# A change to a kernel

A Trainium2 kernel in raw Bass. Each change is traced through the code before it is run; then its result is given, and at the end why.

## The inputs

From the reference program:

~~~python
kernel_name = 'mk_seq_preln_d1_jaxref_r4_6215c9'
~~~

The reference program's inputs, by name, type and shape:

~~~text
L0_attn_x: float32 [8, 1024, 256]
L0_attn_in_proj_w: float32 [1024, 256]
L0_attn_conv_w: float32 [512, 512, 4]
L0_attn_conv_b: float32 [512]
L0_attn_dt_w: float32 [512, 512]
L0_attn_dt_b: float32 [512]
L0_attn_A_log: float32 [512, 16]
L0_attn_D: float32 [512]
L0_attn_B_w: float32 [16, 512]
L0_attn_C_w: float32 [16, 512]
L0_attn_out_w: float32 [256, 512]
L0_ffn_gate_w: float32 [8, 256]
L0_ffn_w_gate: float32 [8, 256, 352]
L0_ffn_w_up: float32 [8, 256, 352]
L0_ffn_w_down: float32 [8, 352, 256]
L0_ffn_sw_gate: float32 [256, 352]
L0_ffn_sw_up: float32 [256, 352]
L0_ffn_sw_down: float32 [352, 256]
L0_ffn_shared_gate_w: float32 [1, 256]
~~~

## The kernel

This version passes the check below. Parts that the changes do not touch are left out, as marked.

~~~python
from contextlib import ExitStack
import concourse.bass as bass
from concourse import mybir
F32 = mybir.dt.float32
F32R = mybir.dt.float32r
I32 = mybir.dt.int32
U32 = mybir.dt.uint32
ALU = mybir.AluOpType
ACT = mybir.ActivationFunctionType
AX = mybir.AxisListType
BATCH, SEQ, DM = 8, 1024, 256
DI, NS, TAPS = 512, 16, 4
EXPERTS, HID = 8, 352
TOK = BATCH * SEQ
P = 128
TC = 256
CHUNKS = TOK // TC
PER_SEQ = SEQ // TC
NT = TC // P
KM = DM // P
KD = DI // P
FFNS = EXPERTS + 1
HB = 3
HROWS = [P, P, HID - 2 * P]
UNITS = HB
PICKS = 2
TILE = TC
CAP = TOK + TILE
TILES = TOK * PICKS // TILE + EXPERTS
XG_ROWS = EXPERTS * CAP + TILE
OUT_ROWS = TOK + TILE
HALO = TAPS - 1
# ... lines 33 to 40 stand in the diff
ID_COL, W_COL = DM, DM + 1
LN_EPS, STATE_EPS, DT_MIN, DT_MAX, CLIP = 1e-5, 1e-6, 1e-4, 1.0, 5.0
CLIP_EXP = 0.006737946999085467
EVACS, PROJ_USES, POST_USES = 8, 10, 6
HEAD = 1
class Chunk:
    def __init__(self, pair, par):
        self.pair, self.par = pair, par
        self.index = pair * 2 + par
    def plus(self, n):
        k = self.par + n
        return Chunk(self.pair + k // 2, k % 2)
    def fixed(self):
        return isinstance(self.index, int)
# ... lines 55 to 62 stand in the diff
    x_v = x.rearrange("(c k p) d -> c p k d", p=P, k=NT)
    out_v = out[0:TOK, :].rearrange("(c k p) d -> c p k d", p=P, k=NT)
    xg = nc.dram_tensor("x_by_expert", [XG_ROWS, ROW], F32, kind="Internal").ap()
    b_scratch = nc.dram_tensor("b_scratch", [2, NS, TC], F32, kind="Internal").ap()
    ctx = ExitStack()
    with ctx:
        def sb(name, shape, dt=F32):
            return ctx.enter_context(nc.sbuf_tensor(name, shape, dt))
        def sem(name):
            return ctx.enter_context(nc.semaphore(name))
        w_gu = sb("w_gu", [P, KM, 2 * HID])
        w_dn = sb("w_dn", [P, HB, DM])
# ... lines 75 to 85 left out
        neg_a = sb("neg_a", [P, KD, NS])
# ... lines 87 to 93 left out
        eps_col = sb("eps_col", [P, 1])
# ... lines 95 to 98 left out
        mask = sb("mask", [P, 1])
# ... lines 100 to 104 left out
        xnT = [sb(f"xnT{i}", [P, KM, HALO + TC], F32R) for i in range(2)]
        uT = sb("uT", [P, KD, TC])
        b_row = sb("b_row", [NS, TC])
        dtu = [sb(f"dtu{i}", [P, KD, TC]) for i in range(2)]
        zs = [sb(f"zs{i}", [P, NT, DI]) for i in range(2)]
# ... lines 110 to 119 stand in the diff
        x_res = sb("x_res", [P, NT, DM])
        x1 = [sb(f"x1_{i}", [P, NT, DM]) for i in range(2)]
# ... lines 122 to 126 left out
        xn2T = sb("xn2T", [P, KM, TC])
# ... lines 128 to 154 left out
        t_used = sb("t_used", [P, TILES])
        t_row = sb("t_row", [P, TILES])
# ... lines 157 to 163 stand in the diff
            views[name] = []
            for _ in range(2):
                views[name].append(late[:, at:at + k * n].rearrange("p (k n) -> p k n", k=k))
                at += k * n
        t_gu, t_dn, xt, xtT, yt = (views[name] for name, _, _ in parts)
        raw_z = late[:, KD * (TAPS * DI + DM):KD * (TAPS * DI + DM) + KM * DI].rearrange("p (k i) -> p k i", k=KM)
        raw_conv = late[:, 0:KD * TAPS * DI].rearrange("p (m t j) -> p m t j", m=KD, t=TAPS)
        raw_x = late[:, KD * TAPS * DI:KD * (TAPS * DI + DM)].rearrange("p (m i) -> p m i", m=KD)
        ids = [sb(f"ids{i}", [P, NT], U32) for i in range(2)]
        wts = [sb(f"wts{i}", [P, NT]) for i in range(2)]
# ... lines 174 to 180 stand in the diff
        dve_const = sem("dve_const")
        a_exp_done = sem("a_exp_done")
# ... lines 183 to 190 left out
        mask_done = sem("mask_done")
# ... lines 192 to 204 left out
        dtu_ready = sem("dtu_ready")
        da_ready = sem("da_ready")
# ... lines 207 to 213 stand in the diff
        aid_ready = sem("aid_ready")
        aid_added = sem("aid_added")
        y_ready = sem("y_ready")
        o_ready = sem("o_ready")
        o_free = sem("o_free")
# ... lines 219 to 241 left out
        up_ready = sem("up_ready")
        hg_ready = sem("hg_ready")
        h_ready = sem("h_ready")
        dn_ready = sem("dn_ready")
        mix_done = sem("mix_done")
        settled = sem("settled")
        pool_settled = sem("pool_settled")
        sp_settled = sem("sp_settled")
# ... lines 250 to 255 stand in the diff
            body.start()
            c0 = Chunk(0, 0)
            body(c0, None, c0.plus(1), c0.plus(2))
            with body.eng.Fori(0, (CHUNKS - 4) // 2) as i:
                for c in (Chunk(i, 1), Chunk(i, 1).plus(1)):
                    body(c, c.plus(-1), c.plus(1), c.plus(2))
# ... lines 262 to 273 left out
        def counted(t):
            return Chunk(t.pair + CHUNKS // 2, t.par)
# ... lines 276 to 280 left out
        def _(sp):
            def sp_wait(sem_, value):
                wait(sp, sem_, value)
                sp.sem_inc(sp_settled, 1)
            def load_x(c):
                sp_wait(pr_ready, c.plus(-2).index * PROJ_USES + 1)
# ... lines 287 to 290 left out
            def write_b(c):
                sp_wait(b_ready, c.index + 1)
                sp_wait(b_loaded[0], c.plus(-1).index * 32)
                sp_wait(b_loaded[1], c.plus(-1).index * 32)
                sp.dma_start(b_scratch[c.par, :, :], b_row[:, :]).then_inc(b_written, 16)
            def load_b(c, p):
                sp_wait(b_written, c.index * 16 + 16)
                sp_wait(v_mul, c.index * NS + NEAR * (p - 1))
                src = b_scratch[c.par, NEAR * p:NEAR * (p + 1), :].rearrange("n t -> (n t)") \
# ... lines 300 to 302 left out
            def store(c):
                sp_wait(mix_done, c.index + 1 + HEAD)
                sp.dma_start(out_v[c.index, :, :, :], x1[c.par][:, :, :]).then_inc(x1_stored[c.par], 16)
            class Body(Phases):
                eng = sp
                def start(self):
# ... lines 309 to 323 left out
                    sp.dma_start(w_gu[:, :, :], wgu[EXPERTS, :, :, :]).then_inc(w_early, 16)
                    sp.dma_start(w_dn[:, :, :], wd[EXPERTS, :, :, :]).then_inc(w_early, 16)
# ... lines 326 to 341 left out
                def before_tiles(self):
                    sp.wait_ge(tab_ready, 1)
                    for e in range(EXPERTS):
                        row = sp.value_load(tab_zero[0:1, e:e + 1], min_val=0, max_val=XG_ROWS - TILE)
                        sp.dma_start(xg_rows(row), zeros[:, :, :]).then_inc(zero_done, 16)
# ... lines 347 to 350 left out
                def load_tokens(self, t):
                    row = sp.value_load(tab[0:1, 1, bass.ds(t.index, 1)], min_val=0, max_val=XG_ROWS - TILE)
                    sp_wait(o_ready, POST_USES * CHUNKS + t.index - 1)
                    sp_wait(ids_ready, t.index - 1)
                    sp.dma_start(xt[t.par], xg_rows(row)).then_inc(xt_loaded[t.par], 16)
                def tile(self, t, last):
                    e = sp.value_load(tab[0:1, 0, bass.ds(t.index, 1)], min_val=0, max_val=EXPERTS)
                    sp_wait(gu_ready, (counted(t).index - 1) * UNITS)
# ... lines 359 to 362 left out
                    sp_wait(dn_ready, counted(t).index + HEAD)
# ... lines 364 to 371 left out
        def _(pe):
            mm = nc.tensor.matmul
            def transposes(bank, tiles):
                for n, tile in enumerate(tiles):
                    last = nc.tensor.transpose(bank[:, n * P:(n + 1) * P], tile, ident[:, :])
                return last
            def proj_norm(c):
                pe.wait_ge(xn_ready, c.index * NT + NT)
                wait(pe, evac, c.index * EVACS - 1)
# ... lines 381 to 411 left out
            def proj_z(c, k):
                pe.wait_ge(evac, c.index * EVACS + 5 + k)
                for n, (b, (x_part, w_part)) in enumerate((b, q) for b in range(KM) for q in PASSES):
                    last = mm(pr_bank[k][:, :], xnT[x_part][:, b, HALO + k * P:HALO + (k + 1) * P],
                              w_z[w_part][:, b, :], start=(n == 0), stop=(n == KM * len(PASSES) - 1))
                last.then_inc(pr_ready, 1)
            def proj_skip(c, k):
                pe.wait_ge(zs_done, c.index * NT + k + 1)
                for b in range(KD):
                    last = mm(pr_bank[k][:, b * P:(b + 1) * P], uT[:, b, k * P:(k + 1) * P], diag_d[:, b, :],
# ... lines 422 to 435 stand in the diff
                pe.wait_ge(o_free, c.index * POST_USES + 2 + HEAD)
                for k in range(NT):
                    for b in range(KD):
                        last = mm(o_bank[:, k * DM:(k + 1) * DM], yT[:, b, k * P:(k + 1) * P], w_out[:, b, :],
                                  start=(b == 0), stop=(b == KD - 1))
                last.then_inc(o_ready, 1)
            def post_norm(c):
                pe.wait_ge(xn2_ready, c.index * NT + NT)
                pe.wait_ge(o_free, c.index * POST_USES + 3 + HEAD)
                transposes(o_bank, [xn2[c.par][:, k, b * P:(b + 1) * P] for b in range(KM) for k in range(NT)]) \
                    .then_inc(o_ready, 1)
            def post_route(c):
                pe.wait_ge(o_free, c.index * POST_USES + 4 + HEAD)
# ... lines 449 to 453 left out
            def post_rank(c):
                pe.wait_ge(sel_ready, c.index + 1)
                for k in range(NT + 1):
                    for b in range(min(k + 1, NT)):
# ... lines 458 to 467 stand in the diff
                    for b in range(KM):
# ... lines 469 to 481 stand in the diff
            def tile_transpose(t):
                pe.wait_ge(xt_loaded[t.par], t.pair * 16 + 16)
                pe.wait_ge(o_free, CHUNKS * POST_USES + t.index + HEAD)
                transposes(o_bank, [xt[t.par][:, k, b * P:(b + 1) * P] for b in range(KM) for k in range(NT)]) \
# ... lines 486 to 497 left out
            class Body(Phases):
                eng = pe
                def start(self):
                    pe.sem_inc(dn_ready, 1 + HEAD)
# ... lines 502 to 508 left out
                    pe.wait_ge(comp_done, TAPS * KM + 1)
                    pe.wait_ge(low_done, TAPS * KM + 1)
# ... lines 511 to 517 left out
                def __call__(self, scan, post, proj, norm):
                    for slot in range(NS):
                        if slot == 0 and post:
                            state_transpose(post, NS - 1)
                        if slot > 0 and scan:
# ... lines 523 to 535 stand in the diff
                        if norm and slot == NS - 1:
# ... lines 537 to 577 stand in the diff
                wait(act, aid_added, c.index * len(AIDED) + i - 1)
                af(aid[i % 2][:, :], tr_bank[1][:, :], ACT.Copy, scale=c_tok[c.par][:, 1, n:n + 1]) \
# ... lines 580 to 582 left out
            def take_normed(c):
# ... lines 584 to 586 left out
                else:
                    tail = xnT[0][:, :, TC:TC + HALO]
                    if c.par == 0:
                        act.wait_ge(mask_done, c.pair)
                        af(xnT[0][:, :, 0:HALO], tail, ACT.Copy, scale=mask[:, 0:1]).then_inc(halo_done, 1)
                    else:
                        af(xnT[0][:, :, 0:HALO], tail, ACT.Copy).then_inc(halo_done, 1)
# ... lines 594 to 596 left out
            def project(c, slot):
                done = c.index * PROJ_USES
                if slot in (2, 4):
                    h = slot // 2 - 1
                    act.wait_ge(pr_ready, done + 2 + h)
                    for j in range(2):
                        b = 2 * h + j
                        last = af(uT[:, b, :], pr_bank[1 - h][:, j * TC:(j + 1) * TC], ACT.Identity,
                                  bias=vec[:, 0, b:b + 1])
                    last.then_inc(evac, 1)
                if slot == 7:
                    for h in range(2):
                        act.wait_ge(pr_ready, done + 4 + h)
                        for j in range(2):
                            b = 2 * h + j
                            last = af(dt[c.par][:, b, :], pr_bank[1 - h][:, j * TC:(j + 1) * TC], ACT.Sigmoid,
                                      bias=vec[:, 1, b:b + 1])
                        last.then_inc(evac, 1)
                if slot == 8:
                    act.wait_ge(pr_ready, done + 6)
                    wait(act, b_written, c.index * 16)
                    af(b_row[:, :], pr_bank[1][0:NS, 0:TC], ACT.Copy).then_inc(b_ready, 1)
                    af(c_tok[c.par][:, :, :], pr_bank[1][:, TC:TC + NT * NS].rearrange("p (k n) -> p k n", k=NT),
                       ACT.Copy).then_inc(evac, 1)
                if slot in (9, 10):
                    k = slot - 9
                    act.wait_ge(pr_ready, done + 7 + k)
                    wait(act, y_ready, c.index - 1)
                    af(zs[c.par][:, k, :], pr_bank[k][:, :], ACT.Tanh, scale=0.5).then_inc(zt_ready, 1)
                if slot in (14, 15):
                    k = slot - 14
                    act.wait_ge(pr_ready, done + 9 + k)
                    af(acc[c.par][:, k, :], pr_bank[k][:, :], ACT.Copy).then_inc(evac, 1)
            def finish(c, slot):
                if slot in (1, 2):
                    h = slot - 1
# ... lines 633 to 647 stand in the diff
                act.wait_ge(h_ready, c.index * UNITS + u + HEAD)
                af(up[0:rows, (c.par + u) % 2, :], bank[0:rows, TC:2 * TC], ACT.Copy).then_inc(up_ready, 1)
            class Body(Phases):
                eng = act
                def start(self):
                    act.sem_inc(up_ready, 1 + HEAD)
                    act.wait_ge(w_early, 16 * EARLY_LOADS)
                    af(a_exp[:, :, :], a_raw[:, :, :], ACT.Exp).then_inc(a_exp_done, 1)
                    for n in range(TAPS * KM):
                        act.wait_ge(comp_mm, n + 1)
                        af(w_conv[0][:, n // KM, n % KM, :], banks[n][:, :], ACT.Copy).then_inc(comp_done, 1)
                    af(w_z[0][:, :, :], raw_z, ACT.Copy).then_inc(comp_done, 1)
                    act.wait_ge(pool_const, 11)
                    act.wait_ge(dve_const, 3)
                    take_normed(Chunk(0, 0))
# ... lines 663 to 678 stand in the diff
                            finish(post, slot)
                        if proj:
# ... lines 681 to 687 stand in the diff
                    self.turned(Chunk(0, 0))
                def turned(self, t):
                    act.wait_ge(o_ready, CHUNKS * POST_USES + t.index + 1)
# ... lines 691 to 703 stand in the diff
                    act.wait_ge(dn_ready, counted(t).index + 2 + HEAD)
                    if not (t.fixed() and t.pair == 0):
# ... lines 706 to 712 stand in the diff
                    act.sem_inc(mix_done, 1)
            run(Body())
        @block.gpsimd
        def _(pool):
            def b_times_dtu(c, n):
                piece = n // NEAR
                if n == 0:
# ... lines 720 to 729 stand in the diff
                pool.wait_ge(aid_ready, c.index * len(AIDED) + i + 1)
                pool.wait_ge(taken[1], c.index * NS + n)
                wait(pool, aid_added, c.index * len(AIDED) + i)
                a = acc[c.par][:, 1, :]
                nc.gpsimd.tensor_tensor(out=a, in0=a, in1=aid[i % 2][:, :], op=ALU.add).then_inc(aid_added, 1)
# ... lines 735 to 746 left out
            def hidden(c, u):
                rows = HROWS[u]
                pool.wait_ge(hg_ready, c.index * UNITS + u + 2 + HEAD)
                pool.wait_ge(up_ready, c.index * UNITS + u + 2 + HEAD)
# ... lines 751 to 753 left out
            class Body(Phases):
                eng = pool
                def start(self):
                    pool.sem_inc(h_ready, 1 + HEAD)
# ... lines 758 to 761 left out
                    nc.gpsimd.memset(eps_col[:, :], STATE_EPS).then_inc(pool_const, 1)
                    nc.gpsimd.memset(halo_zero[:, :, :], 0.0).then_inc(pool_const, 1)
                    nc.gpsimd.memset(mask[:, :], 0.0).then_inc(pool_const, 1)
# ... lines 765 to 792 left out
                def __call__(self, scan, post, proj, norm):
                    for slot in range(NS):
                        n = slot + MUL_LEAD
                        if scan and n < NS:
                            b_times_dtu(scan, n)
                        if scan and proj and n >= NS:
# ... lines 799 to 812 stand in the diff
                def before_tiles(self):
# ... lines 814 to 824 left out
                def send(self, t):
                    pool.wait_ge(yt_ready, t.index + 1)
                    pool.wait_ge(ids_ready, t.index + 1)
                    if not (t.fixed() and t.index == 0):
                        last = t.plus(-1)
                        pool.wait_ge(sent[last.par], (last.pair + 1) * NT * 16)
                    pool.sem_inc(pool_settled, 1)
                    for k in range(NT):
                        nc.gpsimd.indirect_dma_start(
                            out=out[:, :], out_offset=bass.IndirectOffsetOnAxis(
                                ap=ids[t.par][:, k:k + 1], axis=0),
                            in_=yt[t.par][:, k, :], in_offset=None, compute_op=ALU.add).then_inc(sent[t.par], 16)
            run(Body())
        @block.vector
        def _(dve):
# ... lines 840 to 859 left out
            def normed(dst, src, mv, rstd, ready):
                for k in range(NT):
                    vec_e.tensor_scalar(out=dst[:, k, 0:DM], in0=src[:, k, :], scalar1=mv[:, k, 0:1],
                                        scalar2=rstd[:, k:k + 1], op0=ALU.subtract, op1=ALU.mult).then_inc(ready, 1)
            def norm_stats(c):
                dve.wait_ge(x_loaded[c.par], c.pair * 16 + 16)
# ... lines 866 to 869 left out
            def low_normed(c):
                if c.fixed() and c.index == 0:
                    vec_e.tensor_copy(xnT[1][:, :, 0:HALO], halo_zero[:, :, :])
                else:
                    tail = xnT[1][:, :, TC:TC + HALO]
                    if c.par == 0:
                        dve.wait_ge(mask_done, c.pair)
                        vec_e.tensor_scalar(out=xnT[1][:, :, 0:HALO], in0=tail, scalar1=mask[:, 0:1], scalar2=None,
                                            op0=ALU.mult).then_inc(halo_low, 1)
# ... lines 879 to 882 left out
                vec_e.tensor_tensor(out=xnT[1][:, :, HALO:HALO + TC],
                                    in0=pr_bank[0][:, :].rearrange("p (b t) -> p b t", b=KM),
                                    in1=xnT[0][:, :, HALO:HALO + TC], op=ALU.subtract).then_inc(xn_low, 1)
# ... lines 886 to 893 left out
            def proj_gate(c, k):
                dve.wait_ge(zt_ready, c.index * NT + k + 1)
                g = zs[c.par][:, k, :]
                vec_e.scalar_tensor_tensor(out=g, in0=g, scalar=1.0, in1=pr_bank[k][:, :], op0=ALU.add,
# ... lines 898 to 926 stand in the diff
                        continue
                    if n == 0:
                        dve.wait_ge(evac, c.index * EVACS + 8)
                    dve.wait_ge(tr_ready, c.index * NS * NT + NT * n + k + 1)
# ... lines 931 to 935 left out
                    vec_e.scalar_tensor_tensor(out=a, in0=tr_bank[k][:, :], scalar=c_tok[c.par][:, k, n:n + 1],
                                               in1=a, op0=ALU.mult, op1=ALU.add).then_inc(taken[k], 1)
            def post_gate(c):
# ... lines 939 to 942 left out
                vec_e.scalar_tensor_tensor(out=a, in0=a, scalar=0.5, in1=zs[c.par][:, :, :], op0=ALU.mult,
                                           op1=ALU.mult).then_inc(y_ready, 1)
# ... lines 945 to 951 stand in the diff
                    r = x1[c.par][:, :, :].rearrange("p k d -> p (k d)")
                    step.did(vec_e.tensor_tensor(out=r, in0=o_bank[:, :], in1=x_res[:, :, :]
                                                 .rearrange("p k d -> p (k d)"), op=ALU.add))
                    step.sync()
# ... lines 956 to 966 stand in the diff
                    dve.wait_ge(o_free, c.index * POST_USES + 5 + HEAD)
# ... lines 968 to 983 left out
                                                         op0=ALU.is_equal))
# ... lines 985 to 991 stand in the diff
                    step.did(vec_e.reciprocal(r_w[:, :, :], r_den[:, :, :]))
# ... lines 993 to 995 left out
                    step.did(vec_e.tensor_copy(w_sh[c.par][:, :], r_w[:, 1, :]))
# ... lines 997 to 1003 stand in the diff
                                                   in1=base[:, :], op=ALU.add)
                        step.did(last)
                    step.sync()
                    vec_e.tensor_tensor(out=base[:, :], in0=o_bank[:, NT * EXPERTS:(NT + 1) * EXPERTS],
                                        in1=base[:, :], op=ALU.add).then_inc(o_free, 1)
# ... lines 1009 to 1018 left out
                if slot == 15:
                    dve.wait_ge(scat_done[c.par], c.pair * PICKS * NT * 16 + 16 + NT * 16)
# ... lines 1021 to 1038 stand in the diff
            def tile_table():
                done = [0]
# ... lines 1041 to 1066 left out
            class Body(Phases):
                eng = dve
                def start(self):
                    dve.sem_inc(hg_ready, 1 + HEAD)
                    dve.sem_inc(o_free, HEAD)
                    dve.sem_inc(mix_done, HEAD)
# ... lines 1073 to 1085 left out
                    vec_e.tensor_scalar_mul(neg_a[:, :, :], a_exp[:, :, :], -1.0).then_inc(dve_const, 1)
# ... lines 1087 to 1096 left out
                    dve.wait_ge(comp_done, TAPS * KM + 1)
# ... lines 1098 to 1105 left out
                    proj_dt(Chunk(0, 0))
                    proj_gate(Chunk(0, 0), 0)
                    proj_gate(Chunk(0, 0), 1)
# ... lines 1109 to 1115 stand in the diff
                            scans(scan, slot, self.flag)
                        if slot == 0 and proj:
                            low_normed(proj)
                        if slot == 0 and post:
# ... lines 1120 to 1127 stand in the diff
                            proj_dt(proj)
                        if proj and slot in (12, 13):
                            proj_gate(proj, slot - 12)
                        if norm and slot == 2:
                            norm_stats(norm)
                        if norm and slot == 3:
# ... lines 1134 to 1140 stand in the diff
                    tile_table()
                def tile(self, t, last):
                    dve.wait_ge(xt_loaded[t.par], t.pair * 16 + 16)
                    if not (t.fixed() and t.pair == 0):
                        dve.wait_ge(sent[t.par], t.pair * NT * 16)
# ... lines 1146 to 1152 stand in the diff
    import numpy as np
    import concourse.bacc as bacc
# ... lines 1155 to 1158 left out
    def rows(a):
# ... lines 1160 to 1190 left out
~~~

## The check

Each version is built for the chip and then run in the instruction-level simulator with its race detector on. The run must end, and the outputs must be finite and agree with the reference within bounds. A version can fail by a data race, a semaphore race, a deadlock, NaN or inf, wrong values, a read of memory that it has not written, or a refusal by the build. The simulator fills memory that was never written with NaN and refuses most reads of bytes that still belong to an earlier tile. The race detector takes semaphore waits and drains, with what follows from them, as order. Queue order serves between TensorE's matmuls and transposes, except in the row-tile case below; on another engine it does not order a compute instruction's write after an earlier compute instruction's read, whatever the distance. It also counts as data races, when nothing orders them, two engines on one PSUM bank and 32-partition quadrant, reads included; two matmuls from different row tiles of one tiling mode into one bank and quadrant; and two Pool instructions in which different Q7 cores both read or both write the same 16 partitions, the cores being counted from each operand's start partition. A wait on an engine's compute instruction covers its earlier compute instructions. Most reads of SBUF or PSUM bytes last written under another tensor's name are refused, padding included.

## Change 1, to the kernel above

~~~diff
--- before.py
+++ after.py
@@ -33,8 +33,9 @@
 NEAR = 4
 PIECES = NS // NEAR
 THRING = 2 * HB
-RING = 4
-MUL_LEAD, DECAY_LEAD = 3, 2
+VRING = 8
+DA_BANKS = 3
+MUL_LEAD, EPS_LEAD = 5, 3
 PASSES = [(0, 0), (0, 1), (1, 0)]
 AIDED = range(12, 14)
 ROW = DM + 4
@@ -55,8 +56,8 @@
 def wait(eng, sem, value):
     if not isinstance(value, int) or value > 0:
         eng.wait_ge(sem, value)
-UNIT_SLOT = [9, 10, 11]
-DOWN_SLOT, MIX_SLOT = 13, 14
+UNIT_SLOT = [11, 12, 13]
+DOWN_SLOT, MIX_SLOT = 14, 15
 def units_of(slot):
     return [u for u in range(UNITS) if UNIT_SLOT[u] == slot]
 def build(nc, x, wx, wconv, wz, wdt, wbc, wout, conv_b, dt_b, d_skip, a_log, wgate, wgu, wd, out):
@@ -110,10 +111,9 @@
         c_tok = [sb(f"c_tok{i}", [P, NT, NS]) for i in range(2)]
         acc = [sb(f"acc{i}", [P, NT, DI]) for i in range(2)]
         b_all = [sb(f"b_all{i}", [P, NEAR, TC]) for i in range(2)]
-        room = sb("room", [P, 2 * RING + 2, KD, TC])
-        v = [room[:, i, :, :] for i in range(RING)]
-        da = [room[:, RING + i, :, :] for i in range(RING)]
-        dt = [room[:, 2 * RING + i, :, :] for i in range(2)]
+        room = sb("room", [P, VRING + 2, KD, TC])
+        v = [room[:, i, :, :] for i in range(VRING)]
+        dt = [room[:, VRING + i, :, :] for i in range(2)]
         aid = [sb(f"aid{i}", [P, DI]) for i in range(2)]
         carry = sb("carry", [P, NS, KD])
         yT = sb("yT", [P, KD, TC])
@@ -157,7 +157,7 @@
         tab = sb("tab", [P, 2, TILES], I32)
         tab_zero = sb("tab_zero", [P, EXPERTS], I32)
         parts = [("t_gu", KM, 2 * HID), ("t_dn", HB, DM), ("xt", NT, ROW), ("xtT", KM, TILE), ("yt", NT, DM)]
-        assert max(2 * sum(k * n for _, k, n in parts), KD * (TAPS * DI + DM) + KM * DI) <= (2 * RING + 2) * KD * TC
+        assert max(2 * sum(k * n for _, k, n in parts), KD * (TAPS * DI + DM) + KM * DI) <= (VRING + 2) * KD * TC
         late = room[:, :, :, :].rearrange("p r b t -> p (r b t)")
         views, at = {}, 0
         for name, k, n in parts:
@@ -174,7 +174,11 @@
         hid = sb("hid", [P, THRING, TC])
         up = sb("up", [P, 2, TC])
         banks = [ctx.enter_context(nc.psum_tensor(f"bank{i}", [P, 512], F32)) for i in range(8)]
-        tr_bank, gu_bank, pr_bank, o_bank, dn_bank = banks[0:2], banks[2:4], banks[4:6], banks[6], banks[7]
+        tr_bank, pr_bank, o_bank, da_bank = banks[0:2], banks[2:4], banks[4], banks[5:8]
+        def gu_bank(c, u, tiled):
+            return da_bank[(c.par + u) % 2] if tiled else o_bank
+        def dn_bank(tiled):
+            return da_bank[2] if tiled else o_bank
         w_early = sem("w_early")
         w_raw = sem("w_raw")
         pool_const = sem("pool_const")
@@ -207,7 +211,7 @@
         v_mul = sem("v_mul")
         v_ready = sem("v_ready")
         clip_done = sem("clip_done")
-        s_ready = sem("s_ready")
+        half_ready = sem("half_ready")
         carry_done = sem("carry_done")
         tr_ready = sem("tr_ready")
         taken = [sem(f"taken{i}") for i in range(NT)]
@@ -250,6 +254,10 @@
         NORM_STEPS = 2 * NT
         POST_STEPS = 1 + 2 * NT + (2 * NT + 1 + PICKS * NT) + 5 + (NT + 2) + 1
         EARLY_LOADS, RAW_LOADS = 11, 2
+        def da_slot(n, h):
+            return da_bank[(2 * n + h) % DA_BANKS]
+        def halves(c, n):
+            return (c.index * NS + n) * 2
         def hid_slot(c, u):
             return (u + c.par * UNITS) % THRING
         def run(body):
@@ -422,14 +430,16 @@
                               start=True, stop=True)
                 last.then_inc(pr_ready, 1)
             def state_transpose(c, n):
-                pe.wait_ge(s_ready, c.index * NS + n + 1)
+                pe.wait_ge(half_ready, halves(c, n + 1))
                 for k in range(NT):
                     wait(pe, taken[k], c.index * NS + n)
-                    transposes(tr_bank[k], [v[n % RING][:, b, k * P:(k + 1) * P] for b in range(KD)]) \
+                    transposes(tr_bank[k], [v[n % VRING][:, b, k * P:(k + 1) * P] for b in range(KD)]) \
                         .then_inc(tr_ready, 1)
             def post_y(c, h):
                 pe.wait_ge(y_ready, c.index + 1)
                 wait(pe, o_free, c.index * POST_USES + h + HEAD)
+                if h == 0:
+                    pe.wait_ge(mix_done, c.index + HEAD)
                 transposes(o_bank, [acc[c.par][:, k, b * P:(b + 1) * P]
                                     for b in (2 * h, 2 * h + 1) for k in range(NT)]).then_inc(o_ready, 1)
             def post_out(c):
@@ -458,10 +468,13 @@
                         last = mm(o_bank[:, k * EXPERTS:(k + 1) * EXPERTS], (upper if b == k else ones)[:, :],
                                   sel[:, b, :], start=(b == 0), stop=(b == min(k, NT - 1)))
                 last.then_inc(o_ready, 1)
-            def gate_up(c, u, w, xT):
-                bank = gu_bank[(c.par + u) % 2]
-                pe.wait_ge(hg_ready, c.index * UNITS + u + HEAD)
-                pe.wait_ge(up_ready, c.index * UNITS + u + HEAD)
+            def gate_up(c, u, w, xT, tiled):
+                bank = gu_bank(c, u, tiled)
+                one = 0 if tiled else 1
+                if u == 0 and not tiled:
+                    pe.wait_ge(o_free, (c.index + 1) * POST_USES + HEAD)
+                pe.wait_ge(hg_ready, c.index * UNITS + u + HEAD + one)
+                pe.wait_ge(up_ready, c.index * UNITS + u + HEAD + one)
                 rows = HROWS[u]
                 for g in range(2):
                     col = g * HID + u * P
@@ -469,13 +482,13 @@
                         last = mm(bank[0:rows, g * TC:(g + 1) * TC], w[:, b, col:col + rows], xT[:, b, :],
                                   start=(b == 0), stop=(b == KM - 1))
                 last.then_inc(gu_ready, 1)
-            def down(c, w):
+            def down(c, w, tiled):
                 pe.wait_ge(h_ready, c.index * UNITS + HB + 1 + HEAD)
                 pe.wait_ge(mix_done, c.index + HEAD)
                 for k in range(NT):
                     for m in range(HB):
                         rows = HROWS[m]
-                        last = mm(dn_bank[:, k * DM:(k + 1) * DM],
+                        last = mm(dn_bank(tiled)[:, k * DM:(k + 1) * DM],
                                   hid[0:rows, hid_slot(c, m), k * P:(k + 1) * P], w[0:rows, m, :],
                                   start=(m == 0), stop=(m == HB - 1))
                 last.then_inc(dn_ready, 1)
@@ -523,13 +536,13 @@
                             state_transpose(scan, slot - 1)
                         if post and slot in (1, 2):
                             post_y(post, slot - 1)
-                        if post and slot == 4:
+                        if post and slot == 3:
                             post_out(post)
+                        if post and slot == 6:
+                            post_norm(post)
                         if post and slot == 7:
-                            post_norm(post)
-                        if post and slot == 8:
                             post_route(post)
-                        if post and slot == 10:
+                        if post and slot == 9:
                             post_rank(post)
                         if proj:
                             project(proj, slot)
@@ -537,41 +550,53 @@
                             proj_norm(norm)
                         if post:
                             for u in units_of(slot):
-                                gate_up(post, u, w_gu, xn2T)
+                                gate_up(post, u, w_gu, xn2T, False)
                             if slot == DOWN_SLOT:
-                                down(post, w_dn)
+                                down(post, w_dn, False)
                 def before_tiles(self):
                     tile_transpose(Chunk(0, 0))
                 def tile(self, t, last):
                     c = counted(t)
                     pe.wait_ge(o_free, CHUNKS * POST_USES + t.index + 1 + HEAD)
                     pe.wait_ge(gu_loaded[t.par], t.pair * 16 + 16)
-                    gate_up(c, 0, t_gu[t.par], xtT[t.par])
+                    gate_up(c, 0, t_gu[t.par], xtT[t.par], True)
                     if not last:
                         tile_transpose(t.plus(1))
-                    gate_up(c, 1, t_gu[t.par], xtT[t.par])
+                    gate_up(c, 1, t_gu[t.par], xtT[t.par], True)
                     if not (t.fixed() and t.index == 0):
                         self.tile_down(t.plus(-1))
-                    gate_up(c, 2, t_gu[t.par], xtT[t.par])
+                    gate_up(c, 2, t_gu[t.par], xtT[t.par], True)
                     if last:
                         self.tile_down(t)
                 def tile_down(self, t):
                     pe.wait_ge(dn_loaded[t.par], t.pair * 16 + 16)
-                    down(counted(t), t_dn[t.par])
+                    down(counted(t), t_dn[t.par], True)
             run(Body())
         @block.scalar
         def _(act):
             af = nc.scalar.activation
-            def decays(c, n):
-                if n == 0:
+            def decays(c, n, h):
+                if n == 0 and h == 0:
                     act.wait_ge(dt_ready, c.index + 1)
-                wait(act, s_ready, c.index * NS + n - RING + 1)
-                for b in range(KD):
-                    last = af(da[n % RING][:, b, :], dt[c.par][:, b, :], ACT.Exp, scale=neg_a[:, b, n:n + 1])
+                wait(act, half_ready, halves(c, n) + h - DA_BANKS + 1)
+                for j in range(2):
+                    b = 2 * h + j
+                    last = af(da_slot(c.par * NS + n, h)[:, j * TC:(j + 1) * TC], dt[c.par][:, b, :], ACT.Exp,
+                              scale=neg_a[:, b, n:n + 1])
                 last.then_inc(da_ready, 1)
             def add_eps(c, n):
                 act.wait_ge(v_mul, c.index * NS + n + 1)
-                af(v[n % RING][:, :, :], v[n % RING][:, :, :], ACT.Identity, bias=eps_col[:, 0:1]).then_inc(v_ready, 1)
+                af(v[n % VRING][:, :, :], v[n % VRING][:, :, :], ACT.Identity, bias=eps_col[:, 0:1]) \
+                    .then_inc(v_ready, 1)
+            def keep_last(c, n):
+                act.wait_ge(half_ready, halves(c, n + 1))
+                src = v[n % VRING][:, :, TC - 1]
+                if c.par:
+                    if n == 0:
+                        act.wait_ge(mask_done, c.pair + 1)
+                    af(carry[:, n, :], src, ACT.Copy, scale=mask[:, 0:1]).then_inc(carry_done, 1)
+                else:
+                    af(carry[:, n, :], src, ACT.Copy).then_inc(carry_done, 1)
             def aid_product(c, n):
                 i = n - AIDED[0]
                 act.wait_ge(tr_ready, c.index * NS * NT + NT * n + NT)
@@ -633,15 +658,15 @@
                     act.wait_ge(o_ready, c.index * POST_USES + h + 1)
                     af(yT[:, 2 * h:2 * h + 2, :], o_bank[:, :].rearrange("p (b t) -> p b t", b=2), ACT.Copy) \
                         .then_inc(o_free, 1)
-                if slot == 7:
+                if slot == 6:
                     act.wait_ge(o_ready, c.index * POST_USES + 4)
                     af(xn2T[:, :, :], o_bank[:, :].rearrange("p (b t) -> p b t", b=KM), ACT.Copy).then_inc(o_free, 1)
-                if slot == 10:
+                if slot == 9:
                     act.wait_ge(r_in_ready, c.index * 2 + 2)
                     af(r_exp[:, :, :], r_in[:, :, :], ACT.Exp).then_inc(r_exp_ready, 1)
-            def gate(c, u):
+            def gate(c, u, tiled):
                 rows = HROWS[u]
-                bank = gu_bank[(c.par + u) % 2]
+                bank = gu_bank(c, u, tiled)
                 act.wait_ge(gu_ready, c.index * UNITS + u + 1)
                 act.wait_ge(dn_ready, c.index + HEAD)
                 af(hid[0:rows, hid_slot(c, u), :], bank[0:rows, 0:TC], ACT.Tanh, scale=0.5).then_inc(th_ready, 1)
@@ -663,16 +688,17 @@
                     for slot in range(NS):
                         project(Chunk(0, 0), slot)
                     take_normed(Chunk(0, 1))
-                    for n in range(DECAY_LEAD):
-                        decays(Chunk(0, 0), n)
+                    for n in range(EPS_LEAD):
                         add_eps(Chunk(0, 0), n)
+                    for n, h in ((0, 0), (0, 1), (1, 0)):
+                        decays(Chunk(0, 0), n, h)
                 def __call__(self, scan, post, proj, norm):
+                    def ahead(n):
+                        return (None, 0) if not scan else (scan, n) if n < NS else (proj, n - NS)
                     for slot in range(NS):
-                        n = slot + DECAY_LEAD
-                        ahead = (None, 0) if not scan else (scan, n) if n < NS else (proj, n - NS)
-                        if ahead[0]:
-                            decays(*ahead)
-                            add_eps(*ahead)
+                        c, n = ahead(slot + 1)
+                        if c:
+                            decays(c, n, 1)
                         if scan and slot - 1 in AIDED:
                             aid_product(scan, slot - 1)
                         if post:
@@ -681,7 +707,15 @@
                             project(proj, slot)
                         if post:
                             for u in units_of(slot):
-                                gate(post, u)
+                                gate(post, u, False)
+                        c, n = ahead(slot + 2)
+                        if c:
+                            decays(c, n, 0)
+                        if scan:
+                            keep_last(scan, slot)
+                        c, n = ahead(slot + EPS_LEAD)
+                        if c:
+                            add_eps(c, n)
                         if norm and slot == NS - 1:
                             take_normed(norm)
                 def before_tiles(self):
@@ -691,13 +725,13 @@
                     af(xtT[t.par], o_bank[:, :].rearrange("p (b t) -> p b t", b=KM), ACT.Copy).then_inc(o_free, 1)
                 def tile(self, t, last):
                     c = counted(t)
-                    gate(c, 0)
+                    gate(c, 0, True)
                     if not last:
                         self.turned(t.plus(1))
-                    gate(c, 1)
+                    gate(c, 1, True)
                     if not (t.fixed() and t.index == 0):
                         self.tile_out(t.plus(-1))
-                    gate(c, 2)
+                    gate(c, 2, True)
                     if last:
                         self.tile_out(t)
                 def tile_out(self, t):
@@ -706,7 +740,7 @@
                         act.wait_ge(sent[t.par], t.pair * NT * 16)
                     act.wait_ge(ids_ready, t.index + 1)
                     for k in range(NT):
-                        last = af(yt[t.par][:, k, :], dn_bank[:, k * DM:(k + 1) * DM], ACT.Copy,
+                        last = af(yt[t.par][:, k, :], dn_bank(True)[:, k * DM:(k + 1) * DM], ACT.Copy,
                                   scale=wts[t.par][:, k:k + 1])
                     last.then_inc(yt_ready, 1)
                     act.wait_ge(yt_ready, t.index + 1)
@@ -720,10 +754,10 @@
                     pool.wait_ge(dtu_ready, c.index + 1)
                 if n % NEAR == 0:
                     pool.wait_ge(b_loaded[piece % 2], (c.index * 2 + piece // 2 + 1) * 16)
-                wait(pool, tr_ready, c.index * NS * NT + NT * (n - RING + 1))
-                wait(pool, carry_done, c.index * NS + n - RING + 1)
+                wait(pool, tr_ready, c.index * NS * NT + NT * (n - VRING + 1))
+                wait(pool, carry_done, c.index * NS + n - VRING + 1)
                 row = b_all[piece % 2][:, n % NEAR:n % NEAR + 1, :].to_broadcast([P, KD, TC])
-                nc.gpsimd.tensor_tensor(out=v[n % RING][:, :, :], in0=dtu[c.par][:, :, :], in1=row, op=ALU.mult) \
+                nc.gpsimd.tensor_tensor(out=v[n % VRING][:, :, :], in0=dtu[c.par][:, :, :], in1=row, op=ALU.mult) \
                     .then_inc(v_mul, 1)
             def aid_sum(c, n):
                 i = n - AIDED[0]
@@ -799,14 +833,14 @@
                             b_times_dtu(proj, n - NS)
                         if scan and slot - 1 in AIDED:
                             aid_sum(scan, slot - 1)
-                        if post and slot == 5:
+                        if post and slot == 4:
                             rstd(o_rstd, o_var, o_var_ready, o_rstd_ready, post)
                         if norm and slot == 2:
                             rstd(p_rstd, p_var, p_var_ready, p_rstd_ready, norm)
                         if post:
                             for u in units_of(slot):
                                 hidden(post, u)
-                        if post and slot == 12:
+                        if post and slot == 11:
                             scatter(post, 0)
                         if post and slot == 15:
                             scatter(post, 1)
@@ -898,29 +932,23 @@
                                            op1=ALU.mult).then_inc(zs_done, 1)
             def scans(c, n, flag):
                 with dve.If(flag > 0):
-                    dve.wait_ge(da_ready, c.index * NS + n + 1)
-                    vec_e.tensor_scalar_max(da[n % RING][:, :, :], da[n % RING][:, :, :], CLIP_EXP).then_inc(clip_done, 1)
-                    dve.wait_ge(clip_done, c.index * NS + n + 1)
+                    dve.wait_ge(da_ready, halves(c, n + 1))
+                    for h in range(2):
+                        bank = da_slot(c.par * NS + n, h)
+                        vec_e.tensor_scalar_max(bank[:, :], bank[:, :], CLIP_EXP).then_inc(clip_done, 1)
+                    dve.wait_ge(clip_done, halves(c, n + 1))
                     settle()
-                dve.wait_ge(da_ready, c.index * NS + n + 1)
-                if n == 0:
-                    wait(dve, carry_done, c.index * NS)
                 dve.wait_ge(v_ready, c.index * NS + n + 1)
-                for b in range(KD):
-                    init = 0.0 if c.fixed() and c.index == 0 else carry[:, n, b:b + 1]
-                    s = v[n % RING][:, b, :]
-                    last = vec_e.tensor_tensor_scan(s, da[n % RING][:, b, :], s, init, ALU.mult, ALU.add)
-                last.then_inc(s_ready, 1)
-            def keep_last(c, n):
-                dve.wait_ge(s_ready, c.index * NS + n + 1)
-                src = v[n % RING][:, :, TC - 1]
-                if c.par:
-                    if n == 0:
-                        dve.wait_ge(mask_done, c.pair + 1)
-                    vec_e.tensor_scalar(out=carry[:, n, :], in0=src, scalar1=mask[:, 0:1], scalar2=None,
-                                        op0=ALU.mult).then_inc(carry_done, 1)
-                else:
-                    vec_e.tensor_copy(carry[:, n, :], src).then_inc(carry_done, 1)
+                wait(dve, carry_done, c.plus(-1).index * NS + n + 1)
+                for h in range(2):
+                    dve.wait_ge(da_ready, halves(c, n) + h + 1)
+                    for j in range(2):
+                        b = 2 * h + j
+                        init = 0.0 if c.fixed() and c.index == 0 else carry[:, n, b:b + 1]
+                        s = v[n % VRING][:, b, :]
+                        last = vec_e.tensor_tensor_scan(s, da_slot(c.par * NS + n, h)[:, j * TC:(j + 1) * TC], s, init,
+                                                        ALU.mult, ALU.add)
+                    last.then_inc(half_ready, 1)
             def c_times_state(c, n):
                 for k in range(NT):
                     if k == 1 and n in AIDED:
@@ -945,7 +973,7 @@
             def finish(c, slot, step):
                 if slot == 0:
                     post_gate(c)
-                if slot == 5:
+                if slot == 4:
                     dve.wait_ge(o_ready, c.index * POST_USES + 3)
                     dve.wait_ge(res_loaded, c.index * 16 + 16)
                     dve.wait_ge(x1_stored[c.par], c.pair * 16 + 16)
@@ -956,11 +984,11 @@
                     dve.sem_inc(x1_ready, 1)
                     dve.sem_inc(o_free, 1)
                     stats(c, x1[c.par], o_st, o_mv, o_var, step, o_var_ready)
-                if slot == 6:
+                if slot == 5:
                     dve.wait_ge(o_rstd_ready, c.index + 1)
                     dve.wait_ge(scat_done[c.par], c.pair * PICKS * NT * 16 + 16)
                     normed(xn2[c.par], x1[c.par], o_mv, o_rstd, xn2_ready)
-                if slot == 9:
+                if slot == 8:
                     dve.wait_ge(o_ready, c.index * POST_USES + 5)
                     vec_e.tensor_copy(lg[:, :, :], o_bank[:, 0:NT * FFNS].rearrange("p (k e) -> p k e", k=NT)) \
                         .then_inc(o_free, 1)
@@ -985,7 +1013,7 @@
                     step.sync()
                     vec_e.tensor_tensor(out=sel[:, :, :], in0=hot[:, 0, :, :], in1=hot[:, 1, :, :], op=ALU.add) \
                         .then_inc(sel_ready, 1)
-                if slot == 11:
+                if slot == 10:
                     dve.wait_ge(r_exp_ready, c.index + 1)
                     step.did(vec_e.tensor_scalar_add(r_den[:, :, :], r_exp[:, :, :], 1.0))
                     step.sync()
@@ -997,7 +1025,7 @@
                     vec_e.tensor_copy(xn2[c.par][:, :, W_COL], r_w[:, 0, :])
                     step.did(vec_e.tensor_tensor(out=w_second[c.par][:, :], in0=r_exp[:, 0, :],
                                                  in1=r_w[:, 0, :], op=ALU.mult))
-                if slot == 11:
+                if slot == 10:
                     dve.wait_ge(o_ready, c.index * POST_USES + 6)
                     for k in range(NT):
                         last = vec_e.tensor_tensor(out=row_of[:, k, :], in0=o_bank[:, k * EXPERTS:(k + 1) * EXPERTS],
@@ -1021,18 +1049,18 @@
                     vec_e.tensor_copy(xn2[c.par][:, :, W_COL], w_second[c.par][:, :]).then_inc(dest_ready, 1)
                     step.did(vec_e.tensor_scalar_add(token_f[:, :], token_f[:, :], float(TC)))
                     assert step.k == POST_STEPS, step.k
-            def gated(c, u):
+            def gated(c, u, tiled):
                 rows = HROWS[u]
                 dve.wait_ge(th_ready, c.index * UNITS + u + 1)
                 dve.wait_ge(up_ready, c.index * UNITS + u + 2 + HEAD)
                 h = hid[0:rows, hid_slot(c, u), :]
-                vec_e.scalar_tensor_tensor(out=h, in0=h, scalar=1.0, in1=gu_bank[(c.par + u) % 2][0:rows, 0:TC],
+                vec_e.scalar_tensor_tensor(out=h, in0=h, scalar=1.0, in1=gu_bank(c, u, tiled)[0:rows, 0:TC],
                                            op0=ALU.add, op1=ALU.mult).then_inc(hg_ready, 1)
             def mix(c):
                 dve.wait_ge(dn_ready, c.index + 2 + HEAD)
                 for k in range(NT):
                     r = x1[c.par][:, k, :]
-                    last = vec_e.scalar_tensor_tensor(out=r, in0=dn_bank[:, k * DM:(k + 1) * DM],
+                    last = vec_e.scalar_tensor_tensor(out=r, in0=dn_bank(False)[:, k * DM:(k + 1) * DM],
                                                       scalar=w_sh[c.par][:, k:k + 1], in1=r, op0=ALU.mult,
                                                       op1=ALU.add)
                 last.then_inc(mix_done, 1)
@@ -1109,7 +1137,8 @@
                 def __call__(self, scan, post, proj, norm):
                     step = Steps(post_step, POST_STEPS, post) if post else None
                     for slot in range(NS):
-                        if slot == 0 and scan and not scan.par:
+                        if slot == 2 and scan and not scan.par:
+                            wait(dve, carry_done, scan.index * NS)
                             vec_e.tensor_scalar(out=mask[:, :], in0=mask[:, :], scalar1=-1.0, scalar2=1.0,
                                                 op0=ALU.mult, op1=ALU.add).then_inc(mask_done, 1)
                         if scan:
@@ -1120,8 +1149,6 @@
                             c_times_state(post, NS - 1)
                         if slot > 0 and scan:
                             c_times_state(scan, slot - 1)
-                        if scan:
-                            keep_last(scan, slot)
                         if post:
                             finish(post, slot, step)
                         if proj and slot == 8:
@@ -1134,7 +1161,7 @@
                             norm_apply(norm)
                         if post:
                             for u in units_of(slot):
-                                gated(post, u)
+                                gated(post, u, False)
                             if slot == MIX_SLOT:
                                 mix(post)
                 def before_tiles(self):
@@ -1146,7 +1173,7 @@
                     vec_e.tensor_copy(ids[t.par][:, :], xt[t.par][:, :, ID_COL].bitcast(U32))
                     vec_e.tensor_copy(wts[t.par][:, :], xt[t.par][:, :, W_COL]).then_inc(ids_ready, 1)
                     for u in range(UNITS):
-                        gated(counted(t), u)
+                        gated(counted(t), u, True)
             assert PER_SEQ == 4
             run(Body())
 def kernel(**inputs):
~~~

### Trace

1. The diff in order.
 - Constants: RING 4 becomes VRING 8, DA_BANKS is 3, MUL_LEAD 5, EPS_LEAD 3. Unit slots are 11, 12, 13, down 14, mix 15.
 - `room`: eight v slots and two dt slots; `da` leaves SBUF. The assert on the overlay follows.
 - Banks: tr 0-1, pr 2-3, o 4, da 5-7. Gate/up and down use `o_bank` in the chunk phase and da banks in the tile phase.
 - `s_ready` becomes `half_ready`, two per state; `da_slot` and `halves` are added.
 - PE: state_transpose waits `half_ready`; post_y gains a `mix_done` wait; gate_up gains an `o_free` wait and `one`; post stages move earlier.
 - ACT: decays go per half into PSUM; keep_last moves here; finish slots are 6 and 9.
 - Pool: v ring waits; rstd at slot 4, scatter at 11.
 - DVE: scans per half; the mask flip moves to slot 2 with a `carry_done` wait; finish slots move.

2. Space. `room` was 2*4+2 = 10 entries and is 8+2 = 10, so SBUF does not grow. PSUM stays at eight banks. A decay half is 2*256 fp32 = 2048 bytes, exactly one bank.

3. Operand rules. ACT writes fp32 to PSUM. `tensor_tensor_scan` takes one PSUM tensor (da) and one SBUF tensor (v), with the initial value in SBUF, so only one tensor input is in PSUM. The clip reads and writes PSUM in fp32. Pool touches only v, dtu and b_all, all in SBUF. All legal.

4. Does the first chunk start without a cycle? The ACT prologue does add_eps 0..2 and halves 0, 1, 2 into banks 5, 6, 7. DVE scans(0) needs da_ready 1 then 2, and v_ready 1; on the flagged path it needs da_ready 2. All are met. ACT slot 0 does decays(1,1), half 3, waiting `half_ready` >= 3-3+1 = 1, then half 4 waiting 2. keep_last(0) waits 2, which scans(0) gives. At slot n, half 2n+3 waits 2n+1 and half 2n+4 waits 2n+2, both supplied by scans(n). No cycle is found there.

5. v ring. Pool at slot s multiplies n = s+5 and waits tr_ready 2*(n-7) and carry_done n-7, that is, the transpose and carry of state n-8 = s-3. Both are issued by PE and ACT no later than slot s. 16 is a multiple of 8, so v slots continue cleanly over a chunk boundary.

6. `o_bank` in the chunk phase. Post uses are y0, y1, out, norm, route and rank: six `o_free` increments. Gate_up unit 0 of chunk 0 waits 6+1 = 7 (initial 1 plus 6). It waits hg_ready 2 and up_ready 2, both initial values; unit 1 waits 3, supplied after unit 0's gated read. down waits h_ready 5 = 2+3, after all three units were read. mix(0) raises mix_done to 2, and post_y of chunk 1 waits 1+1 = 2. The shared bank is ordered, and the slots 11 to 15 run forward.

7. Post stage order. PE out slot 3, DVE read 4, Pool rstd 4, DVE normed 5, PE norm and ACT copy 6, route 7, DVE 8, rank and ACT exp 9, DVE 10. Every consumer stands at or after its producer. Nothing blocks.

8. Carry and mask. DVE scans(c,n) waits carry_done (c-1)*16+n+1, covering the ACT write of carry[n]. The ACT rewrite waits halves(c,n+1), after the scans that read it. The mask flip waits carry_done scan.index*16, after ACT's last masked copy and after the preceding take_normed. Ordered.

9. Does the da ring also continue over chunk boundaries? The slot is `da_bank[(2 * n + h) % DA_BANKS]` called with `c.par * NS + n`. Par 0 covers 0..31 and par 1 covers 32..63. From chunk 0 to chunk 1: half 31 is in da_bank[1], half 32 in da_bank[2]; continuous. From Chunk(0,1) to Chunk(1,0) the argument restarts at 0. Half 63 (n=15, h=1) has (2*31+1)%3 = 0, and the next half, 64 by count, has 0%3 = 0. Both are in da_bank[0], physical bank 5, because 64 is not a multiple of 3.

10. Is half 64 held until half 63 is scanned? Its wait is `halves(c, n) + h - DA_BANKS + 1` = 64-3+1 = 62. With scan = Chunk(0,1) and proj = Chunk(1,0), ACT at slot 14 issues decays(scan,15,1), writing half 63 to bank 5 once half_ready reaches 61. After project and finish it takes `ahead(slot + 2)` = (proj, 0) and issues decays(proj,0,0), writing bank 5 when half_ready reaches 62. That value is given by scans(14). The DVE read of half 63 is in scans(15), which produces 64. Printed ACT work between them waits on pr_ready and dt_ready; those come from projection, not scans(15). `keep_last(scan, 14)` follows this write and also needs only 62.

11. Could the DVE side order it? scans(15) waits da_ready 63 and 64; half 64's write gives 65. DVE does not wait for that, and ACT does not wait for DVE. So the ACT write and the DVE scan of the same bank and quadrants are unordered. In slot order the overwrite even tends to precede the scan, so the values would be wrong as well. Halves 65 and 66 are in da_bank[1] and [2], last used by 61 and 62; their waits of 63 and 64 cover those. Only the first half of the wrap is exposed, once per pair.

12. Tile phase. Unit 0 of the first tile waits hg_ready 25, after chunk 7's second gated, which follows all scans on DVE. Units 1 and 2 wait 26 and 27, so da_bank[0] is reused after gated 0. tile_transpose needs xt_loaded, whose load goes through the tab built by DVE after mix(7); lines 347 to 350, left out, are not judged.

13. Weighing: no deadlock or build refusal was found before the Chunk(0,1) to Chunk(1,0) boundary. There the bank rotation by three restarts after 64 halves, leaving ACT's write to bank 5 unordered with DVE's scan read. Wrong values would follow from the same place, but the race detector should report first. Forecast: a data race on a da bank.

Verdict before the run: it fails with a data race (chance of passing: 4 in 100).

### Result

The version failed with a data race.

~~~text
PsumBankConflict: PSUM bank conflict (core 0): Activation WRITE(bank5) and the earlier DVE READ(bank5) both use PSUM bank 5, partitions 0-31, and nothing orders them: the earlier instruction is DVE instruction #291 and engine Activation is only synchronized with DVE instructions through #286.
Prior Instruction I-7983 : DVE TensorScalarPtr out=[dt.float32@room_set+7936:[[10240, 128], [1, 256]]] in=[dt.float32@bank5_set+256:[[512, 128], [1, 256]], dt.float32@carry_set+63:[[64, 128], [1, 1]], dt.float32@room_set+7936:[[10240, 128], [1, 256]]] op0=AluOpType.mult reverse0=False op1=AluOpType.add reverse1=False apply_transpose=False is_tensor_scalar_addr=False is_scalar_tensor_tensor=True is_tensor_tensor_scan=True negate_second_output=False  update:S[half_ready]++1
Current Instruction I-4459 : ACT Activation wait:S[half_ready]>=R[Activation_tmp_4456] out=[dt.float32@bank5_set:[[512, 128], [1, 256]]] in=[dt.float32@room_set+8192:[[10240, 128], [1, 256]], 0, dt.float32@neg_a_set:[[64, 128], [1, 1]], 0] func=ActivationFunctionType.Exp 
~~~

## Trying a fix

Steps 9 and 10 found this. The message's current ACT instruction, reading `neg_a` column 0, is half 64. The prior DVE scan, with `carry_set+63`, is half 63. Both use bank 5. The repair tried here makes half 64 wait for `half_ready` 64; the later halves already wait enough.

~~~diff
--- before.py
+++ after.py
@@ -579,5 +579,6 @@
                 if n == 0 and h == 0:
                     act.wait_ge(dt_ready, c.index + 1)
-                wait(act, half_ready, halves(c, n) + h - DA_BANKS + 1)
+                lead = DA_BANKS - 1 if c.par or n or h else 0
+                wait(act, half_ready, halves(c, n) + h - lead)
                 for j in range(2):
                     b = 2 * h + j
~~~

At each even chunk's first half the wait becomes all halves of the chunk before, so half 63 is scanned before bank 5 is rewritten. For chunk 0 it is 0 and is skipped. The new risk is a cycle at ACT slot 14, but `scans(15)` needs only halves 62 and 63 and `v_ready` of state 15, all issued earlier by ACT. Nothing printed in DVE slot 14 needs later ACT work. A hidden fault in later chunks or tiles remains possible. Chance of passing: 85 in 100.

The patched version passed the check.

The run confirms that the bank 5 conflict is gone and that the new wait closes no cycle; the patched version was not run on a chip. The patch cures the fault without excess order. ACT gives up running that one decay ahead of `scans` of state 15, and `keep_last(scan, 14)` now queues behind it; issuing it later in the slot would spare that. "needs only" is false: `scans` also waits on `carry_done`, for the previous chunk.

## Why change 1 failed

The rule is that a slot may be rewritten only after the read of its last user. A release wait that steps back by the ring size finds that user while the uses take the slots in turn; a restart of the slot number keeps that turn only after a multiple of the ring size.

It comes from the check's rule on two engines in one PSUM bank and from the wait in `decays`. Before the change, `da[n % RING]` was an SBUF ring of four. Sixteen states per chunk are a multiple of four, so the `s_ready` wait always covered the slot's last user.

A chip would be harmed: ACT may overwrite decays before DVE scans them, and the Trainium skill's PSUM page makes two engines on one bank and quadrant at once a collision with wrong data.

The trace in hindsight. Steps 9 and 10 decided it, and what they conclude holds.

Step 12 is false: "hg_ready 25, after chunk 7's second gated", then "26 and 27" and "mix(7)". `CHUNKS` is 8192 / 256 = 32, so the values are 97, chunk 31, 98 and 99, and `mix(31)`; the ordering conclusion survives. Lines 347 to 350 were left open there.

Step 3 is false in "Pool touches only v, dtu and b_all": `aid_sum` also reads and writes `acc` and reads `aid`. Both are in SBUF, so its conclusion stands for them.

Step 8 is false in "after the preceding take_normed": that call stands behind the sixteenth `keep_last`, so `carry_done` does not cover it. It has odd `par` and reads no mask; the masked one is a chunk earlier and is covered.

Step 11's "tends to precede" was a guess; in the failing run the scan came first.

Step 10 is incomplete in "Printed ACT work between them waits on pr_ready and dt_ready": `aid_product(scan, 13)` also stands between the two decays at slot 14 and waits on `tr_ready` and `aid_added`. Those need the transpose of state 13 and an earlier Pool sum, not `scans` of state 15, so the conclusion stands. The patched version adds a real wait of ACT on `scans` of state 15 at that point, and it passed without a deadlock.

To carry over. When a ring's slot number restarts at a chunk or pair boundary while its release wait counts on without restart, check that the uses between restarts are a multiple of the ring size; else work out the last user of each slot across the wrap.
